# A change to a kernel

A Trainium2 kernel in Tile for eight cores. Each change is traced through the code before it is run; then its result is given, and at the end why.

## The inputs

From the reference program:

~~~python
kernel_name = 'mk_macaron_d1_jaxref_r4_16d556'
_drawn_inputs = setup_float32
def setup_float32(seed: int=0):
    np.random.seed(seed)
    _w = jnp.asarray
    def _L0_attn_setup():
        import jax, jax.numpy as jnp
        import numpy as np
        import math
        B, T, D, H = (2, 512, 256, 16)
        DH = D // H
        def rotate_half(x):
            x1 = x[..., ::2]
            x2 = x[..., 1::2]
            return jnp.stack((-x2, x1), axis=-1).reshape(x.shape)
        key = jax.random.key(0)
        k1, k2, k3 = jax.random.split(key, 3)
        x = jax.random.normal(k1, (B, T, D), dtype=jnp.float32)
        Wqkv = jax.random.normal(k2, (3 * D, D), dtype=jnp.float32) * (1.0 / math.sqrt(D))
        Wo = jax.random.normal(k3, (D, D), dtype=jnp.float32) * (1.0 / math.sqrt(D))
        return {'x': x, 'Wqkv': Wqkv, 'Wo': Wo}
    _L0_attn_in = _L0_attn_setup()
    def _L0_ffn_setup():
        import jax, jax.numpy as jnp
        import numpy as np
        TOP_K = 2
        key = jax.random.key(0)
        ks = jax.random.split(key, 6)
        B, S, D, E = (8, 1024, 256, 8)
        s = 1.0 / np.sqrt(D)
        return {'x': jax.random.normal(ks[0], (B, S, D), dtype=jnp.float32), 'Wr': jax.random.normal(ks[1], (D, E), dtype=jnp.float32) * s, 'br': jnp.zeros((E,), dtype=jnp.float32), 'W1': jax.random.normal(ks[2], (E, D, D), dtype=jnp.float32) * s, 'b1': jnp.zeros((E, D), dtype=jnp.float32), 'W2': jax.random.normal(ks[3], (E, D, D), dtype=jnp.float32) * s, 'b2': jnp.zeros((E, D), dtype=jnp.float32)}
    _L0_ffn_in = _L0_ffn_setup()
    _d = {'L0_attn_x': _L0_attn_in['x'], 'L0_attn_Wqkv': _L0_attn_in['Wqkv'], 'L0_attn_Wo': _L0_attn_in['Wo'], 'L0_ffn_Wr': _L0_ffn_in['Wr'], 'L0_ffn_br': _L0_ffn_in['br'], 'L0_ffn_W1': _L0_ffn_in['W1'], 'L0_ffn_b1': _L0_ffn_in['b1'], 'L0_ffn_W2': _L0_ffn_in['W2'], 'L0_ffn_b2': _L0_ffn_in['b2']}
    _x0 = _d['L0_attn_x']
    _d['L0_attn_x'] = jax.random.normal(jax.random.fold_in(jax.random.key(0), 1), (32, 512, 256), dtype=_x0.dtype)
    del _x0
    return _d
def setup_float32(seed=0):
    import zlib
    import numpy as np
    out = dict(_drawn_inputs(seed))
    spreads = {'L0_ffn_br': (0.0, 0.1), 'L0_ffn_b1': (0.0, 0.1), 'L0_ffn_b2': (0.0, 0.1)}
    factors = {}
    for name, (base, spread) in spreads.items():
        noise = np.random.default_rng([zlib.crc32(name.encode()), seed]).standard_normal(out[name].shape)
        drawn = base * np.exp(spread * noise) if base else spread * noise
        out[name] = jnp.asarray(drawn.astype(out[name].dtype))
    for name, factor in factors.items():
        out[name] = (out[name] * factor).astype(out[name].dtype)
    return out
def setup_inputs():
    return {k: jnp.asarray(v).astype(jnp.bfloat16) for k, v in setup_float32(0).items()}
~~~

## The kernel

This version passes the check below.

~~~python
import itertools
import math
import numpy as np
from concourse import bass, bass_isa, mybir
from concourse.libnrt import PhysicalAddress, get_dma_mask_from_physical, logical_to_physical_core_id
BF = mybir.dt.bfloat16
F32 = mybir.dt.float32
U32 = mybir.dt.uint32
ALU = mybir.AluOpType
ACTF = mybir.ActivationFunctionType
ENG = mybir.EngineType
NB = 4
EPS = 1e-5
SAFE = 1e30
def input_shard_spec():
    return {"L0_attn_x": (("core_a", "core_b", "hbm"), None, None)}
def kernel(tc, ins, outs):
    nc = tc.nc
    out = outs[0]
    x = ins["L0_attn_x"]
    Wqkv, Wo = ins["L0_attn_Wqkv"], ins["L0_attn_Wo"]
    Wr, br = ins["L0_ffn_Wr"], ins["L0_ffn_br"]
    W1, b1, W2, b2 = ins["L0_ffn_W1"], ins["L0_ffn_b1"], ins["L0_ffn_W2"], ins["L0_ffn_b2"]
    import ml_dtypes
    pos = np.arange(512, dtype=np.float64)
    freqs = np.exp(-math.log(10000.0) * np.arange(0, 16, 2) / 16.0)
    rowf = freqs[(np.arange(128) % 16) // 2]
    ang = rowf[:, None] * pos[None, :]
    sign = np.where(np.arange(128) % 2 == 0, -1.0, 1.0)[:, None]
    cs = np.concatenate([np.cos(ang), np.sin(ang) * sign], axis=1).astype(ml_dtypes.bfloat16)
    cs_d = nc.inline_tensor(cs, name="rope_cs")
    ident_d = nc.inline_tensor(np.eye(128).astype(ml_dtypes.bfloat16), name="ident_bf16")
    par = ((np.arange(128) % 32) // 16)[:, None]
    hm_d = nc.inline_tensor(np.concatenate([par == 0, par == 1], axis=1).astype(np.float32), name="head_mask")
    iota_d = nc.inline_tensor(np.tile(np.arange(8, dtype=np.float32), (4, 1)), name="iota8")
    from contextlib import ExitStack
    with ExitStack() as es:
        pool = lambda name, bufs, **kw: es.enter_context(tc.sbuf_pool(name=name, bufs=bufs, **kw))
        cst = pool("cst", 1)
        PIECES = [(0, 0, 4), (1, 0, 4), (2, 0, 4), (3, 0, 2), (3, 2, 2)]
        land = [
            nc.dram_tensor(f"land{i}", (7, n * 128, 256), BF, kind="Internal") for i, (_, _, n) in enumerate(PIECES)
        ]
        lands = [l[:, :, :] for l in land]
        cc = es.enter_context(tc.collective(replica_groups=[list(range(8))], shared_outs=lands, sems=len(PIECES)))
        work = pool("work", 2)
        small = pool("small", 4)
        epool = pool("ep", 16)
        ps = es.enter_context(tc.psum_pool(name="ps", bufs=1))
        def mm_ps(shape, dt, name):
            return ps.tile(shape, dt, name=name, tag="aux", bufs=2)
        x0r = cst.tile([4, 256], BF, name="x0r")
        nc.sync.dma_start(out=x0r[:], in_=x[:, 0, :])
        ident = cst.tile([128, 128], BF, name="ident")
        nc.scalar.dma_start(out=ident[:], in_=ident_d[:, :])
        wr_sb = cst.tile([128, 2, 8], BF, name="wr_sb")
        nc.scalar.dma_start(out=wr_sb[:], in_=Wr[:, :].rearrange("(k p) e -> p k e", p=128))
        br_sb = cst.tile([4, 8], BF, name="br_sb")
        nc.gpsimd.dma_start(out=br_sb[:], in_=br[None, :].to_broadcast([4, 8]))
        iota8 = cst.tile([4, 8], F32, name="iota8")
        nc.gpsimd.dma_start(out=iota8[:], in_=iota_d[:, :])
        xs = []
        for b in range(NB):
            t = cst.tile([128, 4, 256], BF, name=f"x{b}")
            nc.sync.dma_start(out=t[:], in_=x[b, :, :].rearrange("(t p) d -> p t d", p=128))
            xs.append(t)
        b1_sb = cst.tile([8, 256], BF, name="b1_sb")
        nc.gpsimd.dma_start(out=b1_sb[:], in_=b1[:, :])
        hm_sb = cst.tile([128, 2], F32, name="hm_sb")
        nc.gpsimd.dma_start(out=hm_sb[:], in_=hm_d[:, :])
        wqkv_r = cst.tile([128, 6, 256], BF, name="wqkv_r")
        nc.scalar.dma_start(out=wqkv_r[:], in_=Wqkv[:, :].rearrange("(m p) d -> p m d", p=128))
        wo_r = cst.tile([128, 2, 256], BF, name="wo_r")
        nc.scalar.dma_start(out=wo_r[:], in_=Wo[:, :].rearrange("(m p) d -> p m d", p=128))
        cs_sb = cst.tile([128, 2, 512], BF, name="cs_sb")
        nc.scalar.dma_start(out=cs_sb[:], in_=cs_d[:, :].rearrange("p (c t) -> p c t", c=2))
        euler = cst.tile([128, 1], F32, name="euler")
        nc.vector.memset(euler[:], math.e)
        ones1 = cst.tile([128, 1], F32, name="ones1")
        nc.vector.memset(ones1[:], 1.0)
        onesf = cst.tile([128, 128], F32, name="onesf")
        nc.vector.memset(onesf[:], 1.0 / 256.0)
        b2_sb = cst.tile([128, 256], BF, name="b2_sb")
        nc.vector.memset(b2_sb[:], 0.0)
        nc.gpsimd.dma_start(out=b2_sb[0:8, :], in_=b2[:, :])
        ohbs = []
        for i in range(2):
            t = cst.tile([128, 4, 128], BF, name=f"ohb{i}")
            nc.vector.memset(t[:], 0.0)
            ohbs.append(t)
        mhalf = cst.tile([128, 4], F32, name="mhalf")
        nc.vector.memset(mhalf[:], -0.5)
        warm = cst.tile([128, 4], F32, name="warm")
        nc.scalar.activation(out=warm[:], in_=mhalf[:], func=ACTF.Gelu)
        VS = []
        for i in range(NB):
            t = cst.tile([128, 4, 16, 17], BF, name=f"vs{i}")
            nc.vector.memset(t[:, :, :, 16:17], 1.0)
            VS.append(t)
        def rstd_of(var, n):
            ve = small.tile([128, n], F32, name="ve")
            nc.vector.tensor_scalar(out=ve[:], in0=var, scalar1=EPS, scalar2=None, op0=ALU.add)
            r = small.tile([128, n], F32, name="rs")
            nc.gpsimd.tensor_tensor(out=r[:], in0=ve[:], in1=mhalf[:, 0:n], op=ALU.pow)
            return r
        def split_hl(src, shape, name):
            hl = small.tile([128, 2] + shape, BF, name=name)
            nc.vector.tensor_copy(out=hl[:, 0], in_=src)
            nc.vector.tensor_tensor(out=hl[:, 1], in0=src, in1=hl[:, 0], op=ALU.subtract)
            return hl
        def ln_fm_pre(xf):
            cat = small.tile([128, 2, 8], F32, name="cat")
            nc.vector.tensor_copy(out=cat[:, :, 0:4], in_=xf[:])
            nc.vector.tensor_tensor(out=cat[:, :, 4:8], in0=xf[:], in1=xf[:], op=ALU.mult)
            return cat
        def ln_fm_a(xf, cat):
            p = mm_ps([128, 8], F32, "t0p")
            for k in range(2):
                nc.tensor.matmul(p[:], lhsT=onesf[:], rhs=cat[:, k, :], start=k == 0, stop=k == 1)
            mq = small.tile([128, 8], F32, name="mq")
            nc.vector.tensor_copy(out=mq[:], in_=p[:])
            var = small.tile([128, 4], F32, name="var")
            nc.vector.tensor_tensor(out=var[:], in0=mq[:, 0:4], in1=mq[:, 0:4], op=ALU.mult)
            nc.vector.tensor_tensor(out=var[:], in0=mq[:, 4:8], in1=var[:], op=ALU.subtract)
            nc.vector.tensor_scalar(out=var[:], in0=var[:], scalar1=0.0, scalar2=EPS, op0=ALU.max, op1=ALU.add)
            r = small.tile([128, 4], F32, name="rs")
            nc.gpsimd.tensor_tensor(out=r[:], in0=var[:], in1=mhalf[:, 0:4], op=ALU.pow)
            xn = small.tile([128, 2, 4], F32, name="xn0")
            nc.vector.tensor_tensor(
                out=xn[:], in0=xf[:], in1=mq[:, 0:4].unsqueeze(1).to_broadcast([128, 2, 4]), op=ALU.subtract
            )
            return xn, r
        def ln_fm_b(xn, r):
            nc.vector.tensor_tensor(
                out=xn[:], in0=xn[:], in1=r[:].unsqueeze(1).to_broadcast([128, 2, 4]), op=ALU.mult
            )
            return split_hl(xn[:], [2, 4], "xnhl")
        def route_logits(hl, tag):
            p = mm_ps([4, 8], F32, "lgp")
            i = 0
            for k in range(2):
                for q in range(2):
                    nc.tensor.matmul(p[:], lhsT=hl[:, q, k, :], rhs=wr_sb[:, k, :], start=i == 0, stop=i == 3)
                    i += 1
            lg = small.tile([4, 8], F32, name="lg")
            nc.vector.tensor_tensor(out=lg[:], in0=p[:], in1=br_sb[:], op=ALU.add)
            m8 = small.tile([4, 8], F32, name="m8")
            nc.vector.max(out=m8[:], in_=lg[:])
            idx = cst.tile([4, 8], U32, name=f"idx{tag}")
            nc.vector.max_index(out=idx[:], in_max=m8[:], in_values=lg[:])
            return idx
        def fetch(idx, b, w1t, w2t):
            for e in range(2):
                w1t[b, e] = wexp.tile([128, 2, 256], BF, name=f"w1_{b}{e}")
                w2t[b, e] = wexp.tile([128, 2, 256], BF, name=f"w2_{b}{e}")
            ei = [nc.sync.value_load(idx[b : b + 1, e : e + 1], min_val=0, max_val=7) for e in range(2)]
            for src, dst in ((W1, w1t), (W2, w2t)):
                for e in range(2):
                    nc.sync.dma_start(
                        out=dst[b, e][:],
                        in_=src[bass.ds(ei[e], 1), :, :].rearrange("o (k p) f -> p (o k) f", p=128),
                    )
        def onehot(idx):
            idf = small.tile([4, 8], F32, name="idf")
            nc.vector.tensor_copy(out=idf[:], in_=idx[:])
            oh = small.tile([4, 2, 8], BF, name="oh")
            for e in range(2):
                nc.vector.tensor_scalar(
                    out=oh[:, e, :], in0=iota8[:], scalar1=idf[:, e : e + 1], scalar2=None, op0=ALU.is_equal
                )
            return oh
        def onehot_T(oh):
            pt = mm_ps([8, 2, 4], BF, "ohp")
            for e in range(2):
                nc.tensor.transpose(pt[:, e, :], oh[:, e, :], ident[0:4, 0:4])
            ohT = small.tile([8, 2, 4], BF, name="ohT")
            nc.vector.tensor_copy(out=ohT[:], in_=pt[:])
            return ohT
        def bias_select(ohT, tag):
            pb = mm_ps([128, 2, 2, 4], F32, "b1p")
            for ec in range(2):
                nc.tensor.matmul(
                    pb[:, ec], lhsT=b1_sb[:, ec * 128 : ec * 128 + 128], rhs=ohT[:], start=True, stop=True
                )
            b1s = cst.tile([128, 2, 2, 4], F32, name=f"b1s{tag}")
            nc.vector.tensor_copy(out=b1s[:], in_=pb[:])
            ohs = small.tile([8, 4], F32, name="ohs")
            nc.vector.tensor_tensor(out=ohs[:], in0=ohT[:, 0, :], in1=ohT[:, 1, :], op=ALU.add)
            nc.vector.tensor_copy(out=ohbs[tag][0:8], in_=ohs[:].unsqueeze(2).to_broadcast([8, 4, 128]))
            return b1s, ohbs[tag]
        wexp = pool("wexp", 1)
        def ln_sums(src, ts):
            n = len(ts)
            st = small.tile([128, n, 6], F32, name="st")
            mv = small.tile([128, n, 2], F32, name="mv")
            for i, t in enumerate(ts):
                nc.vector.bn_stats(out=st[:, i, :], in_=src[:, t, :])
            for i in range(n):
                nc.vector.bn_aggr(out=mv[:, i, :], in_=st[:, i, :])
            return mv, rstd_of(mv[:, :, 1], n)
        def ln_scale(src, ts, mv, r, act=False, xn=None):
            n = len(ts)
            if xn is None:
                xn = work.tile([128, n, 256], BF, name="xn", bufs=3)
            if act:
                nb = small.tile([128, n], F32, name="nb")
                nc.vector.scalar_tensor_tensor(
                    out=nb[:], in0=mv[:, :, 0], scalar=-1.0, in1=r[:], op0=ALU.mult, op1=ALU.mult
                )
            for i, t in enumerate(ts):
                if act:
                    nc.scalar.activation(
                        out=xn[:, i, :], in_=src[:, t, :], func=ACTF.Identity, bias=nb[:, i : i + 1],
                        scale=r[:, i : i + 1],
                    )
                else:
                    nc.vector.tensor_scalar(
                        out=xn[:, i, :], in0=src[:, t, :], scalar1=mv[:, i, 0:1], scalar2=r[:, i : i + 1],
                        op0=ALU.subtract, op1=ALU.mult,
                    )
            return xn
        def ln_stats(src, ts, xn=None):
            return ln_scale(src, ts, *ln_sums(src, ts), xn=xn)
        evac = lambda: tc.high_priority(offset=400)
        def copy(act, out, in_):
            if act:
                nc.scalar.copy(out=out, in_=in_)
            else:
                nc.vector.tensor_copy(out=out, in_=in_)
        def to_T(xn, n, name, act=False, xT=None):
            p = mm_ps([128, 2, n * 128], BF, "tp")
            for t in range(n):
                for k in range(2):
                    nc.tensor.transpose(
                        p[:, k, t * 128 : t * 128 + 128], xn[:, t, k * 128 : k * 128 + 128], ident[:]
                    )
            if xT is None:
                xT = work.tile([128, 2, n * 128], BF, name=name)
            with evac():
                copy(act, xT[:], p[:])
            return xT
        def ffn_h(b, xT, n, r, hT, e):
            p = ps.tile([128, 2, 512], F32, name="sc", tag="sc", bufs=3)
            for ec in range(2):
                for k in range(2):
                    nc.tensor.matmul(
                        p[:, ec, 0 : n * 128], lhsT=r[0][b, e][:, k, ec * 128 : ec * 128 + 128], rhs=xT[:, k, :],
                        start=k == 0, stop=k == 1,
                    )
            for ec in range(2):
                nc.scalar.activation(
                    out=hT[:, e * 2 + ec, :], in_=p[:, ec, 0 : n * 128], func=ACTF.Gelu,
                    bias=r[2][:, ec, e, b : b + 1],
                )
        def ffn_o(b, hT, src, dst, ts, tp, r):
            p = mm_ps([128, 2, 256], F32, "fo")
            for tt in range(2):
                t = tp * 2 + tt
                nc.tensor.matmul(p[:, tt, :], lhsT=r[3][:, b, :], rhs=b2_sb[:], start=True, stop=False)
                for e in range(2):
                    for ec in range(2):
                        nc.tensor.matmul(
                            p[:, tt, :], lhsT=hT[:, e * 2 + ec, t * 128 : t * 128 + 128],
                            rhs=r[1][b, e][:, ec, :], start=False, stop=e == 1 and ec == 1,
                        )
            d0 = ts[0] + tp * 2
            with evac():
                nc.vector.scalar_tensor_tensor(
                    out=dst[:, d0 : d0 + 2, :], in0=p[:], scalar=0.25, in1=src[:, tp * 2 : tp * 2 + 2, :],
                    op0=ALU.mult, op1=ALU.add,
                )
        t0 = {}
        def token0_hidden():
            w1t, w2t, b1s = r1[0], r1[1], r1[2]
            p = mm_ps([128, 4, 2, 2], F32, "h0p")
            for b in range(NB):
                for e in range(2):
                    for ec in range(2):
                        i = 0
                        for k in range(2):
                            for q in range(2):
                                nc.tensor.matmul(
                                    p[:, b, e, ec : ec + 1], lhsT=w1t[b, e][:, k, ec * 128 : ec * 128 + 128],
                                    rhs=hl1[:, q, k, b : b + 1], start=i == 0, stop=i == 3,
                                )
                                i += 1
            h0 = small.tile([128, 4, 2, 2], F32, name="h0")
            nc.vector.tensor_tensor(out=h0[:], in0=p[:], in1=b1s[:].rearrange("p c e b -> p b e c"), op=ALU.add)
            g0 = small.tile([128, 16], F32, name="g0")
            nc.scalar.activation(out=g0[:], in_=h0[:].rearrange("p b e c -> p (b e c)"), func=ACTF.Gelu)
            t0["ghl"] = split_hl(g0[:], [16], "ghl")
        def proj_fm(w, off, hl, name):
            p = mm_ps([128, 2, 4], F32, name)
            for vt in range(2):
                i = 0
                for k in range(2):
                    for q in range(2):
                        nc.tensor.matmul(
                            p[:, vt, :], lhsT=w[:, k, off + vt * 128 : off + 128 + vt * 128], rhs=hl[:, q, k, :],
                            start=i == 0, stop=i == 3,
                        )
                        i += 1
            return p
        def token0_gen():
            p = mm_ps([128, 2, 4], F32, "o0p")
            w2t, ohb, ghl = r1[1], r1[3], t0["ghl"]
            o0 = small.tile([128, 2, 4], F32, name="o0")
            for fc in range(2):
                for b in range(NB):
                    o = p[:, fc, b : b + 1]
                    nc.tensor.matmul(
                        o, lhsT=b2_sb[:, fc * 128 : fc * 128 + 128], rhs=ohb[:, b, 0:1], start=True, stop=False
                    )
                    for e in range(2):
                        for ec in range(2):
                            for q in range(2):
                                c = b * 4 + e * 2 + ec
                                nc.tensor.matmul(
                                    o, lhsT=w2t[b, e][:, ec, fc * 128 : fc * 128 + 128], rhs=ghl[:, q, c : c + 1],
                                    start=False, stop=e == 1 and ec == 1 and q == 1,
                                )
                nc.vector.tensor_copy(out=o0[:, fc, :], in_=p[:, fc, :])
                if fc == 0:
                    yield
            x01 = small.tile([128, 2, 4], F32, name="x01")
            nc.vector.scalar_tensor_tensor(
                out=x01[:], in0=o0[:], scalar=0.25, in1=x0f[:], op0=ALU.mult, op1=ALU.add
            )
            cat = ln_fm_pre(x01)
            yield
            hl = ln_fm_b(*ln_fm_a(x01, cat))
            yield
            p = proj_fm(wT, 512, hl, "v0p")
            v0 = small.tile([128, 2, 4], F32, name="v0")
            nc.vector.tensor_copy(out=v0[:], in_=p[:])
            vhl = split_hl(v0[:], [2, 4], "vhl")
            yield
            p = proj_fm(woT, 0, vhl, "w0p")
            x02 = small.tile([128, 2, 4], F32, name="x02")
            nc.vector.tensor_tensor(out=x02[:], in0=p[:], in1=x01[:], op=ALU.add)
            cat = ln_fm_pre(x02)
            yield
            hl2 = ln_fm_b(*ln_fm_a(x02, cat))
            yield
            t0["idx"] = route_logits(hl2, 1)
            oh = onehot(t0["idx"])
            yield
            ohT = onehot_T(oh)
            yield
            t0["r2"] = ({}, {}) + bias_select(ohT, 1)
            yield
        def qkv_gen(b, state):
            xn = ln_stats(x1s[b], range(4))
            vs = VS[b]
            yield
            xT = to_T(xn, 4, "xTq", b == 0)
            yield
            for i in (1, 0):
                raw = work.tile([128, 2, 512], BF, name="raw")
                for m in range(2):
                    p = mm_ps([128, 512], F32, "qk")
                    for k in range(2):
                        c = i * 256 + m * 128
                        nc.tensor.matmul(
                            p[:], lhsT=wT[:, k, c : c + 128], rhs=xT[:, k, :], start=k == 0, stop=k == 1
                        )
                    with evac():
                        copy(b == 0, raw[:, m, :], p[:])
                    if m == 0:
                        yield
                swp = work.tile([128, 2, 512], BF, name="swp")
                nc.sync.dma_start(out=swp[0:128:2], in_=raw[1:128:2])
                nc.sync.dma_start(out=swp[1:128:2], in_=raw[0:128:2])
                t1 = work.tile([128, 2, 512], BF, name="t1", bufs=1)
                nc.vector.tensor_tensor(
                    out=t1[:], in0=raw[:], in1=cs_sb[:, 0:1, :].to_broadcast([128, 2, 512]), op=ALU.mult
                )
                t2 = work.tile([128, 2, 512], BF, name="t2", bufs=1)
                (nc.gpsimd if b else nc.vector).tensor_tensor(
                    out=t2[:], in0=swp[:], in1=cs_sb[:, 1:2, :].to_broadcast([128, 2, 512]), op=ALU.mult
                )
                rot = work.tile([128, 2, 512], BF, name=("qT", "kT")[i], bufs=(4, 2)[i])
                nc.vector.tensor_tensor(out=rot[:], in0=t1[:], in1=t2[:], op=ALU.add)
                if i == 0:
                    state["q"] = rot
                else:
                    state["k"] = []
                    for par in range(2):
                        kp = work.tile([128, 2, 512], BF, name=f"k{par}", bufs=4)
                        nc.vector.tensor_scalar(
                            out=kp[:], in0=rot[:], scalar1=hm_sb[:, par : par + 1], scalar2=None, op0=ALU.mult
                        )
                        state["k"].append(kp)
                yield
            for tp in range(2):
                p = mm_ps([128, 2, 256], F32, "v")
                for tt in range(2):
                    t = tp * 2 + tt
                    for k in range(2):
                        nc.tensor.matmul(
                            p[:, tt, :], lhsT=xT[:, k, t * 128 : t * 128 + 128], rhs=wT[:, k, 512:768],
                            start=k == 0, stop=k == 1,
                        )
                with evac():
                    nc.vector.tensor_copy(
                        out=vs[:, tp * 2 : tp * 2 + 2, :, 0:16].rearrange("p t h d -> p (t h) d"),
                        in_=p[:].rearrange("p t (h d) -> p (t h) d", d=16),
                    )
                yield
        KINDS = {
            "a0": [(0, 0, 256)],
            "mx": [(1, 128, 128), (3, 384, 128)],
            "b0": [(0, 256, 256)],
            "b1": [(1, 256, 256)],
            "b2": [(2, 256, 256)],
        }
        def burst(state, loc, m, kind):
            qT, kk = state["q"], state["k"]
            pp = [ps.tile([128, 2, 512], F32, name="sc", tag="sc", bufs=3) for _ in range(2)]
            EE = [epool.tile([128, 2, 512], BF, name="E") for _ in range(2)]
            off = 0
            for j, q0, n in KINDS[kind]:
                for par in range(2):
                    for r in range(4):
                        rr = slice(32 * r, 32 * r + 32)
                        nc.tensor.matmul(
                            pp[r // 2][:, r % 2, off : off + n], lhsT=kk[par][rr, m, j * 128 : j * 128 + 128],
                            rhs=qT[rr, m, q0 : q0 + n], start=True, stop=True,
                        )
                        for i in range(q0 // 128, (q0 + n) // 128):
                            loc[m * 8 + r * 2 + par, j, i] = (EE[r // 2], r % 2, off + i * 128 - q0)
                    off += n
            for p, E in zip(pp, EE):
                nc.scalar.activation(out=E[:], in_=p[:], func=ACTF.Exp, scale=0.25)
                if kind in ("a0", "b2"):
                    v = E[:].rearrange("p k (e q) -> p (k e) q", e=2)[:, :, 0:128]
                elif kind == "mx":
                    v = E[:].rearrange("p k (e q) -> p (k e) q", q=128)
                else:
                    continue
                nc.gpsimd.affine_select(
                    out=v, in_=v, pattern=[[0, v.shape[1]], [1, 128]],
                    compare_op=ALU.is_ge, fill=0.0, base=0, channel_multiplier=-1,
                )
        def pv_part(b, loc, m, half, pv, js, first):
            vs = VS[b]
            for h in range(8):
                for i in range(2 * half, 2 * half + 2):
                    for j in range(i + 1):
                        if j not in js:
                            continue
                        E, bank, c = loc[m * 8 + h, j, i]
                        nc.tensor.matmul(
                            pv[:, i % 2, h, :], lhsT=E[:, bank, c : c + 128], rhs=vs[:, j, m * 8 + h, :],
                            start=first, stop=False, skip_group_check=True,
                        )
                        first = False
        def pv_norm(b, m, half, pv, o_sb):
            rc = small.tile([128, 2, 8], F32, name="rc")
            with evac():
                nc.vector.reciprocal(out=rc[:], in_=pv[:, :, :, 16])
                o_v = o_sb[:, 2 * half : 2 * half + 2, m * 128 : m * 128 + 128]
                nc.vector.tensor_tensor(
                    out=o_v.rearrange("p i (h d) -> p i h d", d=16),
                    in0=pv[:, :, :, 0:16], in1=rc[:].unsqueeze(3).to_broadcast([128, 2, 8, 16]), op=ALU.mult,
                )
                junk = small.tile([128, 2, 8], F32, name="junk")
                nc.vector.scalar_tensor_tensor(
                    out=junk[:], in0=rc[:], scalar=1.0, in1=pv[:, :, :, 16], op0=ALU.mult, op1=ALU.add,
                    accum_out=sums[:, b * 4 + half * 2 + m : b * 4 + half * 2 + m + 1],
                )
        CHECKED = [ENG.PE, ENG.DVE, ENG.Pool]
        def guard_flag(lo, hi):
            n = hi - lo
            p = mm_ps([1, n], F32, "gs")
            nc.tensor.matmul(p[:], lhsT=ones1[:], rhs=sums[:, lo:hi], start=True, stop=True)
            good = small.tile([1, n], F32, name="good")
            flag = small.tile([1, 1], U32, name="flag")
            with evac():
                nc.vector.tensor_scalar(out=good[:], in0=p[:], scalar1=SAFE, scalar2=None, op0=ALU.is_lt)
                nc.vector.tensor_reduce(out=flag[:], in_=good[:], axis=mybir.AxisListType.X, op=ALU.min)
            return flag
        def guard(label, part):
            ok = nc.values_load(flags[label][0:1, 0:1], engines=CHECKED, min_val=0, max_val=1)
            with tc.If(ok == 0, preferred_fallthrough_block=False):
                done = tails_done[part]
                exact_attention(part[0], done["o"], done["ts"])
                done["redo"]()
        def exact_attention(b, o_sb, ts):
            qT, kk, vs = states[b]["q"], states[b]["k"], VS[b]
            nt, nj = len(ts), ts[-1] + 1
            q0, n = ts[0] * 128, nt * 128
            ident32 = work.tile([128, 128], F32, name="g_id", bufs=1)
            nc.vector.tensor_copy(out=ident32[:], in_=ident[:])
            for h0 in range(0, 16, 4):
                oTu = work.tile([128, 512], F32, name="g_o", bufs=1)
                nc.vector.memset(oTu[:], 0.0)
                for h in range(h0, h0 + 4):
                    m, r, par = h // 8, (h % 8) // 2, h % 2
                    rr = slice(32 * r, 32 * r + 32)
                    s = work.tile([128, 4, 512], F32, name="g_s", bufs=1)
                    for j0 in range(0, nj, 2):
                        p = ps.tile([128, 2, 512], F32, name="sc", tag="sc", bufs=3)
                        for j in range(j0, j0 + 2):
                            nc.tensor.matmul(
                                p[:, j - j0, 0:n], lhsT=kk[par][rr, m, j * 128 : j * 128 + 128],
                                rhs=qT[rr, m, q0 : q0 + n], start=True, stop=True,
                            )
                        nc.vector.tensor_scalar(
                            out=s[:, j0 : j0 + 2, 0:n], in0=p[:, :, 0:n], scalar1=0.25, scalar2=None, op0=ALU.mult
                        )
                    sv = s[:, 0:nj, 0:n]
                    nc.gpsimd.affine_select(
                        out=sv, in_=sv, pattern=[[-128, nj], [1, n]], compare_op=ALU.is_ge, fill=-3e38, base=q0,
                        channel_multiplier=-1,
                    )
                    mk = work.tile([128, 512], F32, name="g_k", bufs=1)
                    nc.vector.tensor_reduce(
                        out=mk[:, 0:n], in_=sv.rearrange("p j q -> p q j"), axis=mybir.AxisListType.X, op=ALU.max
                    )
                    mx = work.tile([128, 512], F32, name="g_m", bufs=1)
                    nc.gpsimd.partition_all_reduce(mx[:, 0:n], mk[:, 0:n], 128, bass_isa.ReduceOp.max)
                    nc.vector.tensor_tensor(
                        out=sv, in0=sv, in1=mx[:, 0:n].unsqueeze(1).to_broadcast([128, nj, n]), op=ALU.subtract
                    )
                    nc.vector.tensor_scalar(out=sv, in0=sv, scalar1=-100.0, scalar2=None, op0=ALU.max)
                    E = work.tile([128, 4, 512], BF, name="g_e", bufs=1)
                    ev = E[:, 0:nj, 0:n]
                    nc.gpsimd.tensor_tensor(
                        out=ev, in0=euler[:].unsqueeze(2).to_broadcast([128, nj, n]), in1=sv, op=ALU.pow
                    )
                    g = slice(32 * (h - h0), 32 * (h - h0) + 17)
                    po = mm_ps([128, 512], F32, "gO")
                    for j in range(nj):
                        nc.tensor.matmul(
                            po[g, 0:n], lhsT=vs[:, j, h, :], rhs=E[:, j, 0:n], start=j == 0, stop=j == nj - 1
                        )
                    nc.vector.tensor_copy(out=oTu[g, 0:n], in_=po[g, 0:n])
                pt = mm_ps([128, 4, 128], F32, "gT")
                for i in range(nt):
                    nc.tensor.transpose(pt[:, i, :], oTu[:, i * 128 : i * 128 + 128], ident32[:])
                ptv = pt[:, 0:nt, :].rearrange("p i (g d) -> p i g d", d=32)
                rc = small.tile([128, 4, 4], F32, name="g_rc")
                nc.vector.reciprocal(out=rc[:, 0:nt], in_=ptv[:, :, :, 16])
                nc.vector.tensor_tensor(
                    out=o_sb[:, ts[0] : nj, h0 * 16 : h0 * 16 + 64].rearrange("p i (g d) -> p i g d", d=16),
                    in0=ptv[:, :, :, 0:16], in1=rc[:, 0:nt].unsqueeze(3).to_broadcast([128, nt, 4, 16]),
                    op=ALU.mult,
                )
        def pv_half(b, loc, m, half, o_sb):
            pv = mm_ps([128, 2, 8, 17], F32, "pv")
            pv_part(b, loc, m, half, pv, (3, 2, 1, 0), True)
            pv_norm(b, m, half, pv, o_sb)
        tails_done = {}
        def tail_gen(b, o_sb, ts, y, check=None):
            n = len(ts)
            x2 = work.tile([128, n, 256], BF, name="x2", bufs=4)
            made = {}
            def project(oT, tp):
                p = mm_ps([128, 2, 256], F32, "wo")
                for tt in range(2):
                    t = tp * 2 + tt
                    for k in range(2):
                        nc.tensor.matmul(
                            p[:, tt, :], lhsT=oT[:, k, t * 128 : t * 128 + 128], rhs=woT[:, k, :],
                            start=k == 0, stop=k == 1,
                        )
                d0 = ts[0] + tp * 2
                with evac():
                    nc.vector.tensor_tensor(
                        out=x2[:, tp * 2 : tp * 2 + 2, :], in0=p[:], in1=x1s[b][:, d0 : d0 + 2, :], op=ALU.add
                    )
            def redo():
                oT = to_T(o_sb[:, ts[0] : ts[-1] + 1, :], n, "oT")
                for tp in range(n // 2):
                    project(oT, tp)
                if "xn" in made:
                    ln_stats(x2, range(n), made["xn"])
                if "xT" in made:
                    to_T(made["xn"], n, "xT", xT=made["xT"])
            tails_done[b, ts[0]] = {"o": o_sb, "ts": ts, "redo": redo}
            oT = to_T(o_sb[:, ts[0] : ts[-1] + 1, :], n, "oT")
            yield
            for tp in range(n // 2):
                project(oT, tp)
                if tp < n // 2 - 1:
                    yield
            if check:
                guard(check, (b, ts[0]))
            xn = made["xn"] = ln_stats(x2, range(n))
            yield
            xT = made["xT"] = to_T(xn, n, "xT")
            yield
            r2 = t0["r2"]
            hT = work.tile([128, 4, n * 128], BF, name="hT", bufs=3)
            for e in range(2):
                ffn_h(b, xT, n, r2, hT, e)
                yield
            for tp in range(n // 2):
                ffn_o(b, hT, x2, y, ts, tp, r2)
                yield
        def links(arm):
            base = arm.logical - arm.logical % 8
            node = arm.node_id_4
            t0_ = logical_to_physical_core_id(base, node)
            masks = {
                q: get_dma_mask_from_physical(logical_to_physical_core_id(base + q, node), t0_) for q in range(1, 8)
            }
            return arm.logical % 8, PhysicalAddress.from_phys(t0_, node_id=node), masks
        def send(i):
            b, ta, n = PIECES[i]
            src = ys[b][:, ta : ta + n, :]
            for arm in tc.SwitchCoreId([ENG.Pool], n=128):
                r, tgt, masks = links(arm)
                if r:
                    cc.remote_dma(
                        land[i][r - 1, :, :].rearrange("(t p) d -> p t d", p=128), src, remote_sem=cc.sems[i],
                        pid=tgt.pnc, routing_id=tgt.rid, dma_engine_mask=masks[r],
                    )
        def collect(i, last=False):
            b, ta, n = PIECES[i]
            for arm in tc.SwitchCoreId([ENG.Pool, ENG.SP] + ([ENG.Activation] if last else []), n=128):
                r, tgt, masks = links(arm)
                if r == 0:
                    inc = sum(bin(v).count("1") for v in masks.values())
                    cc.wait_inc(cc.sems[i], inc, acquire=[lands[i]])
                    tok = slice(ta * 128, (ta + n) * 128)
                    nc.sync.dma_start(
                        out=out[b, tok, :].rearrange("(t p) d -> p t d", p=128), in_=ys[b][:, ta : ta + n, :]
                    )
                    for q in range(1, 8):
                        eng = nc.scalar if last and q % 2 else nc.sync
                        eng.dma_start(out=out[q * 4 + b, tok, :], in_=land[i][q - 1, :, :])
        x1s = [cst.tile([128, 4, 256], BF, name=f"x1_{b}") for b in range(NB)]
        ys = [cst.tile([128, 4, 256], BF, name=f"y{b}") for b in range(NB)]
        states = [{} for _ in range(NB)]
        wT = cst.tile([128, 2, 768], BF, name="wT")
        woT = cst.tile([128, 2, 256], BF, name="woT")
        sums = cst.tile([128, 16], F32, name="sums")
        xns = []
        order = tc.manual_schedule(engines={ENG.PE, ENG.Activation})
        order.__enter__()
        with tc.manual_schedule(engines={ENG.DVE}):
            p = mm_ps([128, 2, 4], BF, "x0p")
            for k in range(2):
                nc.tensor.transpose(p[:, k, :], x0r[:, k * 128 : k * 128 + 128], ident[0:4, 0:4])
            x0f = cst.tile([128, 2, 4], F32, name="x0f")
            nc.vector.tensor_copy(out=x0f[:], in_=p[:])
            lnf = ln_fm_a(x0f, ln_fm_pre(x0f))
            ls0 = ln_sums(xs[0], range(4))
            hl1 = ln_fm_b(*lnf)
            idx = route_logits(hl1, 0)
            w1t, w2t = {}, {}
            for b in range(NB):
                fetch(idx, b, w1t, w2t)
            oh = onehot(idx)
            ohT = onehot_T(oh)
            xns.append(ln_scale(xs[0], range(4), *ls0))
            b1s, ohb = bias_select(ohT, 0)
            r1 = (w1t, w2t, b1s, ohb)
            xT = to_T(xns[0], 4, "xT")
            wtp = ps.tile([128, 2, 1024], BF, name="sc", tag="sc", bufs=3)
            for k in range(2):
                for m in range(6):
                    nc.tensor.transpose(
                        wtp[:, k, m * 128 : m * 128 + 128], wqkv_r[:, m, k * 128 : k * 128 + 128], ident[:]
                    )
                for m in range(2):
                    nc.tensor.transpose(
                        wtp[:, k, 768 + m * 128 : 896 + m * 128], wo_r[:, m, k * 128 : k * 128 + 128], ident[:]
                    )
            lss = [None, ln_sums(xs[1], range(4))]
            lss.append(ln_sums(xs[2], range(4)))
            nc.scalar.copy(out=wT[:], in_=wtp[:, :, 0:768])
            nc.scalar.copy(out=woT[:], in_=wtp[:, :, 768:1024])
            xns.append(ln_scale(xs[1], range(4), *lss[1]))
        def step(g, n=1):
            for _ in range(n):
                if g is not None:
                    next(g, None)
        g_qkv, g_qkv1 = qkv_gen(0, states[0]), qkv_gen(1, states[1])
        hTs = {}
        def fo(b, tp):
            ffn_o(b, hTs[b], xs[b], x1s[b], range(4), tp, r1)
        for b in range(NB):
            hTs[b] = work.tile([128, 4, 512], BF, name="hT", bufs=3)
            ffn_h(b, xT, 4, r1, hTs[b], 0)
            if b:
                fo(b - 1, 0)
            if b == 3:
                step(g_qkv, 2)
            ffn_h(b, xT, 4, r1, hTs[b], 1)
            if b == 0:
                lss.append(ln_sums(xs[3], range(4)))
            if b < 3:
                xT = to_T(xns[b + 1], 4, "xT")
            if b:
                fo(b - 1, 1)
            if b < 2:
                xns.append(ln_scale(xs[b + 2], range(4), *lss[b + 2], True))
            if b == 1:
                step(g_qkv)
            if b == 2:
                step(g_qkv, 3)
                step(g_qkv1)
        token0_hidden()
        cc.wait_entry_barrier(synchronizes=lands)
        ORDER = [
            (0, "a0"), (0, "mx"), (1, "a0"), (1, "mx"),
            (0, "b2"), (0, "b1"), (0, "b0"), (1, "b2"), (1, "b1"), (1, "b0"),
        ]
        FLAGS = {(1, 6): ("p", 0, 4), (2, 6): ("q", 4, 8), (3, 2): ("r", 8, 12), (3, 6): ("s", 12, 14)}
        GUARDS = {(1, 9): ("p", (0, 0)), (2, 9): ("q", (1, 0))}
        flags = {}
        FETCH = {(1, 1): 0, (1, 9): 1, (2, 9): 2, (3, 3): 3}
        FIRST = ["MK", "MK", "KQ", "AQ", "KQ", "BKQ", "QK", "F", "CKN", "FQK"]
        MID = ["MQ", "XQ", "TQ", "AQ", "TT", "BQ", "Q", "", "CN", ""]
        LAST = ["M1", "11X00", "OOT", "AOT", "OT", "B", "H", "HT", "TTC", "TTH"]
        pend = g_next = g_tok = None
        tails = {}
        g_next = g_qkv
        for b in range(NB):
            loc = {}
            last = b == NB - 1
            o_sb = work.tile([128, 4, 256], BF, name="o_sb", bufs=4)
            if b == 0:
                g_tok = token0_gen()
            g_mine = g_next
            if b == 0:
                g_next = g_qkv1
            else:
                g_next = g_after
            g_after = None
            g_tail = tails[b - 1] = tail_gen(b - 1, pend[4], range(4), ys[b - 1], last and "r") if b else None
            g_old = itertools.chain(tails[1], tails[0]) if last else None
            g_half = tail_gen(b, o_sb, range(0, 2), ys[b], "s") if last else None
            for g, (m, kind) in enumerate(ORDER):
                burst(states[b], loc, m, kind)
                if g == 6 and b + 2 < NB:
                    g_after = qkv_gen(b + 2, states[b + 2])
                    step(g_after)
                if (b, g) in GUARDS:
                    guard(*GUARDS[b, g])
                for c in (FIRST if b == 0 else LAST if last else MID)[g] + {(1, 0): "K", (2, 7): "0"}.get((b, g), ""):
                    if c == "M":
                        step(g_mine)
                    elif c == "K":
                        with evac():
                            step(g_tok)
                    elif c == "O":
                        step(g_old)
                    elif c in "01":
                        step(tails[int(c)])
                    elif c == "T":
                        step(g_tail)
                    elif c == "H":
                        step(g_half)
                    elif c == "Q":
                        step(g_next)
                    elif c == "N":
                        step(g_after)
                    elif c == "F":
                        fo(3, 0 if g < 9 else 1)
                    elif c == "X":
                        pv_half(*pend)
                    else:
                        m_, half = {"A": (0, 0), "B": (1, 0), "C": (0, 1)}[c]
                        pv_half(b, loc, m_, half, o_sb)
                if (b, g) in FLAGS:
                    label, lo, hi = FLAGS[b, g]
                    flags[label] = guard_flag(lo, hi)
                if (b, g) in FETCH:
                    fetch(t0["idx"], FETCH[b, g], t0["r2"][0], t0["r2"][1])
                if last and g == 2:
                    send(1)
                if last and g == 4:
                    send(0)
                if last and g == 7:
                    collect(1)
                if last and g == 9:
                    collect(0)
                    send(2)
            pend = (b, loc, 1, 1, o_sb)
        pv = mm_ps([128, 2, 8, 17], F32, "pv")
        pv_part(3, loc, 1, 1, pv, (3, 2, 1), True)
        step(g_half, 1)
        pv_part(3, loc, 1, 1, pv, (0,), False)
        pv_norm(3, 1, 1, pv, o_sb)
        step(g_half, 1)
        g_b = tail_gen(3, o_sb, range(2, 4), ys[3], "t")
        flags["t"] = guard_flag(14, 16)
        step(g_b, 2)
        step(g_half)
        send(3)
        collect(2)
        step(g_b, 4)
        send(4)
        collect(3, True)
        collect(4, True)
        order.__exit__(None, None, None)
~~~

## The check

Each version is built for the chip and then run in the instruction-level simulator with its race detector on. The run must end, and the outputs must be finite and agree with the reference within bounds. A version can fail by a data race, a semaphore race, a deadlock, NaN or inf, wrong values, a read of memory that it has not written, or a refusal by the build. The simulator fills memory that was never written with NaN and refuses most reads of bytes that still belong to an earlier tile. Tile gives a tile its slot at its first write; tiles of one tag take their slots in the order in which the code first writes them, while other ready work may be reordered; a deadlock over slots is found when the kernel is built.

## Change 1, to the kernel above

~~~diff
--- before.py
+++ after.py
@@ -376,7 +376,7 @@
                     out=t1[:], in0=raw[:], in1=cs_sb[:, 0:1, :].to_broadcast([128, 2, 512]), op=ALU.mult
                 )
                 t2 = work.tile([128, 2, 512], BF, name="t2", bufs=1)
-                (nc.gpsimd if b else nc.vector).tensor_tensor(
+                (nc.gpsimd if b and not i else nc.vector).tensor_tensor(
                     out=t2[:], in0=swp[:], in1=cs_sb[:, 1:2, :].to_broadcast([128, 2, 512]), op=ALU.mult
                 )
                 rot = work.tile([128, 2, 512], BF, name=("qT", "kT")[i], bufs=(4, 2)[i])
@@ -587,6 +587,7 @@
                     yield
             if check:
                 guard(check, (b, ts[0]))
+            yield
             xn = made["xn"] = ln_stats(x2, range(n))
             yield
             xT = made["xT"] = to_T(xn, n, "xT")
@@ -713,9 +714,12 @@
         GUARDS = {(1, 9): ("p", (0, 0)), (2, 9): ("q", (1, 0))}
         flags = {}
         FETCH = {(1, 1): 0, (1, 9): 1, (2, 9): 2, (3, 3): 3}
-        FIRST = ["MK", "MK", "KQ", "AQ", "KQ", "BKQ", "QK", "F", "CKN", "FQK"]
-        MID = ["MQ", "XQ", "TQ", "AQ", "TT", "BQ", "Q", "", "CN", ""]
-        LAST = ["M1", "11X00", "OOT", "AOT", "OT", "B", "H", "HT", "TTC", "TTH"]
+        PLAN = [
+            ["MK", "MK", "KQ", "AQ", "KQ", "BKQ", "QK", "F", "CK", "FQK"],
+            ["KMQ", "XQ", "TQ", "AQ", "TT", "BQ", "Q", "Q", "C", "T"],
+            ["MQ", "XQ", "TQ", "AQ", "TT", "BQ", "Q", "Q", "C0", "T"],
+            ["", "X1", "1100T", "AOT", "OTT", "BO", "OH", "THH", "CTT", "TTH"],
+        ]
         pend = g_next = g_tok = None
         tails = {}
         g_next = g_qkv
@@ -736,12 +740,12 @@
             g_half = tail_gen(b, o_sb, range(0, 2), ys[b], "s") if last else None
             for g, (m, kind) in enumerate(ORDER):
                 burst(states[b], loc, m, kind)
-                if g == 6 and b + 2 < NB:
+                if g == 4 and b + 2 < NB:
                     g_after = qkv_gen(b + 2, states[b + 2])
                     step(g_after)
                 if (b, g) in GUARDS:
                     guard(*GUARDS[b, g])
-                for c in (FIRST if b == 0 else LAST if last else MID)[g] + {(1, 0): "K", (2, 7): "0"}.get((b, g), ""):
+                for c in PLAN[b][g]:
                     if c == "M":
                         step(g_mine)
                     elif c == "K":
@@ -771,9 +775,9 @@
                     flags[label] = guard_flag(lo, hi)
                 if (b, g) in FETCH:
                     fetch(t0["idx"], FETCH[b, g], t0["r2"][0], t0["r2"][1])
-                if last and g == 2:
+                if last and g == 4:
                     send(1)
-                if last and g == 4:
+                if last and g == 6:
                     send(0)
                 if last and g == 7:
                     collect(1)
@@ -789,7 +793,7 @@
         step(g_half, 1)
         g_b = tail_gen(3, o_sb, range(2, 4), ys[3], "t")
         flags["t"] = guard_flag(14, 16)
-        step(g_b, 2)
+        step(g_b, 3)
         step(g_half)
         send(3)
         collect(2)
~~~

### Trace

1. The diff, hunk by hunk.
 - `t2` in `qkv_gen`: Pool only for `b and not i`, so the k pass (`i=1`) runs on VectorE. Tag `t2`, bufs=1.
 - `tail_gen`: a `yield` between `guard(check, ...)` and `ln_stats`. Tags `xn`, `x2`.
 - `FIRST/MID/LAST` become `PLAN`, one row per batch. `N` vanishes, and the `(1,0)` K and `(2,7)` 0 extras are folded in.
 - `g_after` is created at g==4 instead of g==6.
 - The lookup becomes `PLAN[b][g]`.
 - `send(1)` moves from g==2 to g==4, and `send(0)` from 4 to 6.
 - `step(g_b, 2)` becomes `step(g_b, 3)`.

2. Engine move. `in0=swp[:], in1=cs_sb[:, 1:2, :]...` is bf16 in SBUF, and both inputs start at partition 0. The Trainium skill's VectorE hang rule needs two SBUF inputs in different start quadrants, so it is not met. `t1` and `t2` have one slot each. The k pass writes `t2` on VectorE and `rot` reads it; the q pass then writes it on Pool after that release. Neither needs anything later than itself, so there is no cycle. The semaphores are generated from the accesses.

3. `qkv_gen` steps: 1 xn, 2 xT, 3 k first half, 4 k done, 5 q first half, 6 q done, 7 and 8 V. Is every batch finished before its use?
 - Batch 0: the prologue takes 1+3+2 = 6; M at (0,0) and (0,1) gives 8. The first A is at (0,3).
 - Batch 1: one prologue step; row 0 has Q at g = 2,3,4,5,6,9, making 7. M at (1,0) gives 8, before A at (1,3).
 - Batch 2: step 1 at (0,4); row 1 has Q at g = 0,1,2,3,5,6,7, which is 7, total 8. The M at (2,0) meets an exhausted generator, and `next(g, None)` absorbs it.
 - Batch 3: step 1 at (1,4), seven Qs in row 2, total 8. Row 3 needs no M or Q.
 So `states[b]["q"]` and `["k"]` exist before each `burst`, and `VS` before each pv.

4. Does the earlier `g_after` read x1 too soon? At (0,4) it reads `x1s[2]`, written by `fo(2,0)` and `fo(2,1)` in the prologue's b=3 trip. At (1,4) it reads `x1s[3]`, written by F at (0,7) and (0,9). Both precede in the code, so the dependence is recorded.

5. K steps: `token0_gen` has nine. Row 0 has K at g = 0,1,2,4,5,6,8,9, which is 8; "KMQ" at (1,0) gives the ninth, which sets `t0["r2"]`. Step 7 sets `t0["idx"]` at (0,8). `fetch` first uses both at (1,1), after the ninth.

6. Tails. For n=4 the steps are now 1 oT, 2 project, 3 project plus guard, 4 xn, 5 xT, 6 and 7 hidden, 8 and 9 output.
 - Tail 0: T at (1,2), (1,4) twice, (1,9): 4 steps. "C0" at (2,8) is 5, "00" at (3,2) is 6 and 7.
 - Tail 1: the same T pattern in row 2: 4 steps. "1" at (3,1) is 5, "11" at (3,2) is 6 and 7.
 - `g_old = itertools.chain(tails[1], tails[0])`: O at (3,3) and (3,4) gives tail 1 steps 8 and 9. O at (3,5) finds tail 1 exhausted, rolls on within the same `next`, and performs tail 0 step 8. O at (3,6) does step 9.
 - Tail 2: T at g2, g3, g4 twice, g7, g8 twice, g9 twice: 9 steps.
 - n=2 tails have seven steps. `g_half`: H at g6, g7 twice, g9 is 4, then 1+1+1 gives 7. `g_b`: 3+4 = 7.

7. Are the sends early? `send(1)` after (3,4) follows tail 1's step 9. `send(0)` after (3,6) follows tail 0's step 9. `send(2)` after (3,9) follows tail 2's ninth. `send(3)` follows `step(g_half)`, the seventh; `send(4)` follows g_b's seventh. Each `ys` piece is whole. `collect(1)` at g7 and `collect(0)` at g9 come after their sends; only core r==0 waits, and the peers' sends need nothing from its collects.

8. Guards. Flag p is set at (1,6); the guard at (1,9) runs before that g's T, so tail 0 has done three steps, `x2` is whole and `made` is empty. `redo` rewrites `x2`, and xn is computed afterwards. Batch 1 is alike at (2,9). Flag r is set at (3,2), and the guard in tail 2's step 3 is at (3,4). Flag s is set at (3,6), with the guard in `g_half` step 2 at (3,7). Flag t is set before `step(g_b, 3)`. No `KeyError` and no stale downstream tile results. Does oT read an unfinished `o_sb`? X is at g1 in rows 1 to 3 and the first T at g2; H at (3,6) follows A (g3) and B (g5).

9. Slots, with PE and ScalarE held in code order.
 - `xn`, 3 slots: qkv2 lives (0,4)-(1,0), qkv3 (1,4)-(2,0), tail 0 (1,9)-(2,8), tail 1 (2,9)-(3,1), tail 2 (3,4)-(3,7), half (3,7)-(3,9). Never more than two are live.
 - `x2`, 4 slots: the fifth, g_b's, can take tail 1's, last read at (3,4).
 - `hT`, 3 slots: tail 1 and tail 0 at (3,2), tail 2 at (3,8); half's takes tail 1's, freed at (3,4), and g_b's takes tail 0's, freed at (3,6).
 - `xT`, 2 slots: tail 0 from (2,8) and tail 1 from (3,1), both last read at (3,2); tail 2's comes at (3,7), half's at (3,9), and g_b's follows tail 2's reads at (3,8).
 - `xTq`, 2 slots: M at (1,0) reads qkv1's before Q writes qkv2's.
 - `E`, 16 slots: A, B, C, X stay at g3, g5, g8 and the next g1. At (1,1), before X, the live bursts are g3, g7, g8, g9 of batch 0 plus two new ones: 12 tiles.

10. PSUM: the tail of the program calls `step(g_half, 1)` between two `pv_part`s of one `pv`. That step is number 5, `ffn_h`, which uses tag `sc`, so the two `aux` slots are not exhausted. Only the first matmul of `pv` carries start, as the skill's PSUM accumulation rule needs; no other group opens in that bank.

11. Small-pool tags: `rs` for qkv2 is now first written before K step 6 rather than beside it. Its input `x1s[2]` is long ready, so a raised-priority K has nothing circular to wait for. No tile grows and no tag is new.

12. Weighing: nothing found fails. The riskiest new access is `send(0)` reading `ys[0]` after the extra tail step; the O at (3,6), through the chain's rollover at (3,5), closes it. The slot order with fewer held `xn` tiles looks looser than before. The forecast is a pass, with some doubt left for scheduling that the printed code does not show.

Verdict before the run: it passes the check (chance of passing: 90 in 100).

### Result

The version passed the check.

## Why change 1 passed

A near version read memory that it had not written, or went out of bounds:

~~~text
concourse.bass_interp.WorkerFailure: Worker process crashed during simulation: 3 (exit code 1), 5 (exit code 1), 7 (exit code 1)
Worker 3 raised RuntimeError: Attempt to read data for sbuf tensor y1_173 (id: 37) accessed memory that's uninitialized
(The other workers' errors are in this exception's `raised`, and on stderr.)
~~~

From that version to this one:

~~~diff
--- before.py
+++ after.py
@@ -776,7 +776,7 @@
                 if (b, g) in FETCH:
                     fetch(t0["idx"], FETCH[b, g], t0["r2"][0], t0["r2"][1])
-                if last and g == 2:
+                if last and g == 4:
                     send(1)
-                if last and g == 4:
+                if last and g == 6:
                     send(0)
                 if last and g == 7:
~~~

The easiest place to break is the distance between a tail's last `ffn_o` and the `send` that ships its `ys` tile. Tile orders a read behind writes that stand earlier in the code. A read traced before its writer has nothing to wait for.

With `PLAN`, tail 1 needs nine steps. It has four after row 2, the fifth at (3,1) from "X1", and the sixth and seventh at (3,2) from "1100T". Only steps 8 and 9 write `ys[1]`, at (3,3) and (3,4), through O in "AOT" and "OTT". Tail 0 gets its steps 8 and 9 at (3,5) and (3,6).

The kept lines are `if last and g == 4:` before `send(1)` and `if last and g == 6:` before `send(0)`. Each stands after the letters of the same g, so each send follows the last write with no group to spare.

The near version had the same `PLAN` but sent piece 1 at g == 2, before any write of `y1`. Its message says just that: sbuf tensor `y1_173` "accessed memory that's uninitialized". Its `send(0)` at g == 4 would likewise have preceded every write of `ys[0]`; the printed error does not show that one. The rule comes from the code's order, and the message confirms it.

The trace in hindsight. The forecast was right. Step 7 decided it, on the step counts of step 6: `send(1)` after tail 1's ninth step at (3,4), `send(0)` after tail 0's ninth at (3,6). The near run confirms the first of these.

Step 11 is false in "now first written before K step 6 rather than beside it". At g == 6 the old code also ran `step(g_after)` before the letters "QK", so it already stood before K step 6. What changed is that at g == 4 it also precedes K steps 4 and 5. The conclusion is unaffected.

Step 12 named only `send(0)` as the riskiest access; `send(1)` has equally little room. Its "fewer held `xn` tiles" is not borne out as a peak: counted the same way, the old plan also never held more than two, and the batch 2 and 3 `xn` tiles of `qkv_gen` now live longer. The pass settles the doubt about scheduling in the simulator, not on a chip.

To carry over. When a plan string that drives generators changes, or a send is moved, count the steps each generator has taken when the send is traced, and check that the step holding the last write of the sent tile is among them.
